# A change to a kernel

A Trainium2 kernel in raw Bass. Each change is traced through the code before it is run; then its result is given, and at the end why.

## The inputs

From the reference program:

~~~python
kernel_name = 'mk_recurrent_d2_jaxref_r8_09d4a2'
~~~

The reference program's inputs, by name, type and shape:

~~~text
L0_attn_x: float32 [1, 1024, 256]
L0_attn_wq: float32 [256, 16, 128]
L0_attn_wk: float32 [256, 16, 128]
L0_attn_wv: float32 [256, 16, 128]
L0_attn_wo: float32 [16, 128, 256]
L0_attn_q_scale: float32 [128]
L0_attn_k_scale: float32 [128]
L0_ffn_router_w: float32 [32, 256]
L0_ffn_e_bias: float32 [32]
L0_ffn_W_gate: float32 [32, 256, 128]
L0_ffn_W_up: float32 [32, 256, 128]
L0_ffn_W_down: float32 [32, 128, 256]
L0_ffn_shared_gate: float32 [256, 256]
L0_ffn_shared_up: float32 [256, 256]
L0_ffn_shared_down: float32 [256, 256]
L1_attn_Wq: float32 [256, 128]
L1_attn_Wk: float32 [256, 128]
L1_attn_Wkg1: float32 [256, 16]
L1_attn_Wkg2: float32 [16, 128]
L1_attn_bkg2: float32 [128]
L1_attn_Wv: float32 [256, 256]
L1_attn_Wg: float32 [256, 256]
L1_attn_bg: float32 [256]
L1_attn_Wo: float32 [256, 256]
L1_attn_ln1_w: float32 [256]
L1_attn_ln2_w: float32 [256]
L1_attn_W1: float32 [256, 704]
L1_attn_W3: float32 [256, 704]
L1_attn_W2: float32 [704, 256]
L1_ffn_router_w: float32 [256, 64]
L1_ffn_router_bias: float32 [64]
L1_ffn_wg: float32 [64, 256, 64]
L1_ffn_wu: float32 [64, 256, 64]
L1_ffn_wd: float32 [64, 64, 256]
L1_ffn_swg: float32 [2, 256, 256]
L1_ffn_swu: float32 [2, 256, 256]
L1_ffn_swd: float32 [2, 256, 256]
~~~

## The kernel

This version passes the check below. Parts that the changes do not touch are left out, as marked.

~~~python
import concourse.bass as bass
import numpy as np
from concourse import mybir
from contextlib import ExitStack
F32 = mybir.dt.float32
F16 = mybir.dt.float16
I32 = mybir.dt.int32
U32 = mybir.dt.uint32
ALU = mybir.AluOpType
ACT = mybir.ActivationFunctionType
AX = mybir.AxisListType
P = 128
# ... lines 13 to 16 left out
HALF = 512
# ... lines 18 to 21 left out
WSCALE = 64.0
E0, NG0, GE0, TKG0, K0, I0 = 32, 8, 4, 3, 4, 128
CAP = int(np.ceil(1.25 * T / E0))
# ... lines 25 to 31 left out
HID = 704
# ... lines 33 to 95 left out
def layer_norm(nc, env, tag, x, xn, xnT, interleaved=False, loads=None, side=None, stats=None,
               squares=None):
    sem, ident, psum = env["sem"], env["ident"], env["psum"]
    with ExitStack() as local:
# ... lines 100 to 109 left out
        with nc.Block() as block:
# ... lines 111 to 133 left out
            def _(act):
                act.wait_ge(var_ready, 1)
                act.activation(std[:, :], var[:, :], ACT.Sqrt).then_inc(std_ready, 1)
                for n in range(NT):
                    act.wait_ge(xT_ready, n + 1)
                    act.activation(xnT[:, :, n * P:(n + 1) * P],
                                   psum[:, n % 2, 0:D].rearrange("p (c t) -> p c t", c=DC),
                                   ACT.Copy).then_inc(evac_done, 1)
# ... lines 142 to 163 left out
def route0(nc, env, router_w, e_bias):
    sem, psum, ident = env["sem"], env["psum"], env["ident"]
# ... lines 166 to 168 left out
    with ExitStack() as local:
        def tmp(name, shape, dt=F32):
# ... lines 171 to 184 left out
        sg, up = tmp("sg", [P, 2, HALF]), tmp("up", [P, 2, HALF])
        w3_loaded = [sem(f"r0_w3_{i}") for i in range(3)]
        wT_ready, wT_done, gu_ready, silu_done, up_done, h_ready = (sem("r0_" + s) for s in ("wT", "wTd", "gu", "si", "up", "h"))
# ... lines 188 to 204 left out
        with nc.Block() as block:
# ... lines 206 to 213 left out
            def _(pe):
# ... lines 215 to 232 left out
                def shared_gate_up(step):
                    t, ic = step // IC, step % IC
                    if step >= 2:
                        pe.wait_ge(up_done, step - 1)
# ... lines 237 to 251 left out
                pe.wait_ge(up_done, 2 * IC)
# ... lines 253 to 272 left out
            def _(act):
                act.wait_ge(rwT_ready, 1)
                act.activation(rwT[:, :, :], turned, ACT.Copy).then_inc(rwT_done, 1)
                act.wait_ge(logits_ready, 1)
                act.activation(prob[:, :, :], logits, ACT.Sigmoid).then_inc(prob_ready, 1)
                for i in range(3):
                    act.wait_ge(wT_ready, i + 1)
                    act.activation(w3T[i][:, :, :], psum[:, i, :].rearrange("p (c x) -> p c x", c=2),
                                   ACT.Copy).then_inc(wT_done, 1)
                def weights_high(e):
                    act.wait_ge(env["expert_loaded"][e], 48)
                    act.activation(w_h[e][:, :, :], wf[e][:, :, :], ACT.Copy, scale=WSCALE).then_inc(w_high, 1)
                    act.wait_ge(w_high, 2 * e + 1)
                    act.activation(wf[e][:, :, :], wf[e][:, :, :], ACT.Copy, scale=WSCALE).then_inc(w_high, 1)
                for step in range(2 * IC):
                    act.wait_ge(gu_ready, step + 1)
                    if step >= 2:
                        act.wait_ge(h_ready, step - 1)
                    bank = 2 * (step % 2)
                    act.activation(sg[:, step % 2, :], psum[:, bank, :], ACT.Silu).then_inc(silu_done, 1)
                    act.activation(up[:, step % 2, :], psum[:, bank + 1, :], ACT.Copy).then_inc(up_done, 1)
# ... lines 294 to 296 left out
                for c in range(DC):
                    for k, (at, size) in enumerate(cuts):
                        bank = c * len(cuts) + k
                        act.wait_ge(gathered, bank + 1)
                        act.activation(xg_h[:, c, at:at + size], psum[:, bank, 0:size], ACT.Copy).then_inc(xg_done, 1)
            @block.gpsimd
            def _(pool):
                def weights_low(e):
                    pool.wait_ge(w_high, 2 * e + 2)
                    pool.tensor_tensor(w_l[e][:, :, :], wf[e][:, :, :], w_h[e][:, :, :], ALU.subtract).then_inc(w_ready, 1)
# ... lines 307 to 309 left out
                pool.tensor_tensor(xn_l[:, :, :], xn[:, :, :], xn_h[:, :, :], ALU.subtract).then_inc(xn_split, 1)
                for step in range(2 * IC):
                    t, ic = step // IC, step % IC
                    pool.wait_ge(silu_done, step + 1)
                    pool.wait_ge(up_done, step + 1)
                    pool.tensor_tensor(hT[:, ic, t * HALF:(t + 1) * HALF], up[:, step % 2, :], sg[:, step % 2, :],
                                       ALU.mult).then_inc(h_ready, 1)
# ... lines 317 to 374 left out
def experts0(nc, env):
    sem, psum, xg_h, xg_l, yT, wf, loaded = (env[k] for k in ("sem", "psum", "xg_h", "xg_l", "yT", "wf", "expert_loaded"))
    w_h, w_l, w_ready, xnT = (env[k] for k in ("w_h", "w_l", "w_ready", "xnT"))
    with ExitStack() as local:
        def tmp(name, shape, dt=F32):
            return local.enter_context(nc.sbuf_tensor("e0_" + name, shape, dt))
        BANKS = 4
        sg, hf = ([tmp(f"{n}{b}", [P, CAP]) for b in range(BANKS)] for n in ("sg", "hf"))
        h_h, h_l = ([tmp(f"{n}{b}", [P, CAP], F16) for b in range(BANKS)] for n in ("hh", "hl"))
        wh_ready, gu_ready, silu_done, h_ready, hh_ready, hl_ready, y_ready, y_done, x_high = (
# ... lines 385 to 394 left out
        with nc.Block() as block:
# ... lines 396 to 402 left out
            def _(pe):
                def gate_up(i, b):
                    pe.wait_ge(w_ready, EB * i + b + 1)
                    slots = bass.ds((EB * i + b) * CAP, CAP)
                    for j in range(2):
                        out = psum[:, b % BANKS, j * CAP:(j + 1) * CAP]
                        for c in range(DC):
                            wh, wl = w_h[b][:, DC * j + c, :], w_l[b][:, DC * j + c, :]
                            pe.matmul(out, wh, xg_h[:, c, slots], start=(c == 0), stop=False)
                            pe.matmul(out, wh, xg_l[:, c, slots], start=False, stop=False)
                            last = pe.matmul(out, wl, xg_h[:, c, slots], start=False, stop=(c == DC - 1))
                    last.then_inc(gu_ready, 1)
                def down(i, b):
                    pe.wait_ge(hl_ready, EB * i + b + 1)
# ... lines 417 to 426 left out
            def _(act):
                def silu(i, b):
                    act.wait_ge(gu_ready, EB * i + b + 1)
                    act.activation(sg[b % BANKS][:, :], psum[:, b % BANKS, 0:CAP], ACT.Silu,
                                   scale=1.0 / WSCALE).then_inc(silu_done, 1)
                def hidden_high(i, b):
                    act.wait_ge(h_ready, EB * i + b + 1)
                    act.activation(h_h[b % BANKS][:, :], hf[b % BANKS][:, :], ACT.Copy).then_inc(hh_ready, 1)
                def next_high(i, b):
                    act.wait_ge(y_ready, EB * i + b + 1)
                    act.wait_ge(loaded[b], 48 * i + 96)
                    act.activation(w_h[b][:, :, :], wf[b][:, :, :], ACT.Copy, scale=WSCALE).then_inc(wh_ready, 1)
                rounds(act, (0, silu, False), (3, next_high, True), (0, hidden_high, False))
            @block.vector
            def _(dve):
                def hidden(i, b):
                    dve.wait_ge(silu_done, EB * i + b + 1)
                    dve.scalar_tensor_tensor(hf[b % BANKS][:, :], psum[:, b % BANKS, CAP:2 * CAP], 1.0 / WSCALE,
                                             sg[b % BANKS][:, :], ALU.mult, ALU.mult).then_inc(h_ready, 1)
                def hidden_low(i, b):
                    dve.wait_ge(hh_ready, EB * i + b + 1)
                    dve.tensor_tensor(h_l[b % BANKS][:, :], hf[b % BANKS][:, :], h_h[b % BANKS][:, :],
                                      ALU.subtract).then_inc(hl_ready, 1)
                def outputs(i, b):
                    dve.wait_ge(y_ready, EB * i + b + 1)
                    dve.tensor_scalar(yT[:, :, bass.ds((EB * i + b) * CAP, CAP)],
                                      psum[:, BANKS + b % BANKS, 0:DC * CAP].rearrange("p (c s) -> p c s", c=DC),
                                      1.0 / WSCALE, None, ALU.mult).then_inc(y_done, 1)
                def next_low(i, b):
                    dve.wait_ge(wh_ready, EB * i + b + 1)
                    dve.scalar_tensor_tensor(w_l[b][:, :, :], wf[b][:, :, :], WSCALE, w_h[b][:, :, :],
                                             ALU.mult, ALU.subtract).then_inc(w_ready, 1)
                rounds(dve, (0, hidden, False), (3, next_low, True), (0, hidden_low, False), (3, outputs, False))
            @block.gpsimd
            def _(pool):
                high, low = env["xT_h"], env["xT_l"]
                pool.tensor_copy(high[:, :, :], xnT[:, :, :]).then_inc(x_high, 1)
                pool.wait_ge(x_high, 1)
                pool.tensor_tensor(low[:, :, :], xnT[:, :, :], high[:, :, :], ALU.subtract)
def combine0(nc, env):
    sem, psum, ident, ident16 = (env[k] for k in ("sem", "psum", "ident", "ident16"))
    member, yT, w_slot, gate0, hT, w3T = (env[k] for k in ("member", "yT", "w_slot", "gate0", "shared_hT", "shared_wT"))
    IC = IS // P
    with ExitStack() as local:
        def tmp(name, shape, dt=F32):
# ... lines 472 to 477 left out
        with nc.Block() as block:
# ... lines 479 to 528 left out
            def _(dve):
                for s in range(ST):
# ... lines 531 to 534 left out
                    dve.scalar_tensor_tensor(yw_l[:, s, :], psum[:, s % 2, 0:D], w_slot[:, s:s + 1], yw_h[:, s, :],
                                             ALU.mult, ALU.subtract).then_inc(yl_done, 1)
# ... lines 537 to 541 left out
        def tmp(name, shape, dt=F32):
# ... lines 543 to 565 left out
class HeadWeights:
# ... lines 567 to 578 left out
    def split(self, pool, t, b, loads):
        pool.wait_ge(self.w_loaded[b], 48 * loads)
        lift = self.lifts[:, 0:1].to_broadcast([P, DC * 3 * HD])
        flat, high, low = (x[b][:, :, :, :].rearrange("p c j d -> p (c j d)") for x in (self.wf, self.w_h, self.w_l))
        pool.tensor_tensor(high, flat, lift, ALU.mult).then_inc(self.w_high, 1)
# ... lines 584 to 586 left out
        pool.tensor_tensor(low, flat, high, ALU.subtract).then_inc(self.w_ready, 1)
# ... lines 588 to 590 left out
    def split_first(self, pool):
        pool.memset(self.lifts[:, 0:1], WSCALE).then_inc(self.lifts_ready, 1)
        pool.memset(self.lifts[:, 1:2], 1.0 / WSCALE).then_inc(self.lifts_ready, 1)
# ... lines 594 to 596 left out
class SplitWeights:
# ... lines 598 to 602 left out
    def __init__(self, nc, env, w, tmp):
# ... lines 604 to 611 left out
        self.high, self.scaled, self.ready = (sem("e1_" + s) for s in ("ph", "pc", "pr"))
# ... lines 613 to 663 left out
    def split(self, pool, k, b, uses):
        whole = self.wf[b][:, :]
        lift = self.lift.to_broadcast([P, self.WIDTH])
        high, low = self.halves[b][:, 0, :], self.halves[b][:, 1, :]
# ... lines 668 to 670 left out
        pool.tensor_tensor(high, whole, lift, ALU.mult).then_inc(self.high, 1)
        pool.wait_ge(self.high, k + 1)
        pool.tensor_tensor(whole, whole, lift, ALU.mult).then_inc(self.scaled, 1)
        pool.wait_ge(self.scaled, k + 1)
        pool.tensor_tensor(low, whole, high, ALU.subtract).then_inc(self.ready, 1)
# ... lines 676 to 697 left out
def attention0(nc, env, w):
    sem, psum, ident = env["sem"], env["psum"], env["ident"]
# ... lines 700 to 706 left out
    VB = 3
# ... lines 708 to 710 left out
    S_BANK, O_BANK, RING = 0, 6, (4, 5, 7)
# ... lines 712 to 748 left out
    with ExitStack() as local:
        def tmp(name, shape, dt=F32):
# ... lines 751 to 795 left out
        def high_outputs(act, t, g):
            act.wait_ge(of_ready, 2 * t + g + 1)
            act.activation(oT_h[:, bass.ds(t, 1), g * HALF:(g + 1) * HALF].rearrange("p o q -> p (o q)"), of[g][:, :],
                           ACT.Copy).then_inc(o_high, 1)
# ... lines 800 to 805 left out
        def low_outputs(dve, t, g):
            dve.wait_ge(o_high, 2 * t + g + 1)
            low, high = (x[:, bass.ds(t, 1), g * HALF:(g + 1) * HALF].rearrange("p o q -> p (o q)") for x in (oT_l, oT_h))
            dve.tensor_tensor(low, of[g][:, :], high, ALU.subtract).then_inc(o_low, 1)
# ... lines 810 to 819 left out
        with nc.Block() as block:
# ... lines 821 to 894 left out
            def _(pe):
                def wait_bank(t, unit):
                    mine, place = units(t), units(t).index(unit)
                    if place >= len(RING):
                        user = mine[place - len(RING)]
                        high, low = first_unit(t) + place - len(RING) + 1, first_low(t) + lows(mine[:place - len(RING) + 1])
                    else:
# ... lines 902 to 905 left out
                        user, high, low = past[at], first_unit(t) + place - len(RING) + 1, first_low(t) - lows(past[at + 1:])
                    if has_low(user):
                        pe.wait_ge(low_done, low)
                    else:
                        pe.wait_ge(high_done, high)
# ... lines 911 to 997 left out
            def _(act):
                def side(t, unit, r):
# ... lines 1000 to 1005 left out
                    if kind == "qk":
# ... lines 1007 to 1010 left out
                        act.activation(qk[:, two, :, :].rearrange("p n j d -> p (n j d)"), bank, ACT.Copy).then_inc(high_done, 1)
                    elif kind == "turn":
# ... lines 1013 to 1016 left out
                        act.activation(qkT_h[b][:, j, cols], bank, ACT.Copy, scale=qk_scale[:, j:j + 1]).then_inc(high_done, 1)
                    else:
# ... lines 1019 to 1021 left out
                        act.activation(v_h[v % VB][:, 4 * g:4 * g + 4, :].rearrange("p n d -> p (n d)"), bank, ACT.Copy,
                                       scale=1.0 / WSCALE).then_inc(high_done, 1)
# ... lines 1024 to 1032 left out
                def tile(t, m, h, r):
# ... lines 1034 to 1037 left out
                    act.activation(pT[g][:, 0, 4 * h:4 * h + 4, (m % 4) * P:(m % 4 + 1) * P],
                                   bank_of(r, unit).rearrange("p (k q) -> p k q", k=4), ACT.Copy, scale=PROB).then_inc(high_done, 1)
# ... lines 1040 to 1058 left out
            def _(dve):
# ... lines 1060 to 1069 left out
                def side(t, unit, r):
# ... lines 1071 to 1075 left out
                    if kind == "turn":
                        _, j, half = SIDE[s]
                        at = (slice(None), j, slice(half * HALF, (half + 1) * HALF))
                        dve.scalar_tensor_tensor(qkT_l[b][at], bank, qk_scale[:, j:j + 1], qkT_h[b][at],
                                                 ALU.mult, ALU.subtract).then_inc(low_done, 1)
                    else:
                        g = SIDE[s][1]
                        low, high = (x[v % VB][:, 4 * g:4 * g + 4, :].rearrange("p n d -> p (n d)") for x in (v_l, v_h))
                        dve.scalar_tensor_tensor(low, bank, 1.0 / WSCALE, high, ALU.mult, ALU.subtract).then_inc(low_done, 1)
# ... lines 1085 to 1090 left out
                def tile(t, m, h, r):
                    unit, g = ("tile", m, h), m // 4
                    dve.wait_ge(high_done, unit_count(t, unit))
                    high, low = (pT[g][:, part, 4 * h:4 * h + 4, (m % 4) * P:(m % 4 + 1) * P] for part in range(2))
                    dve.scalar_tensor_tensor(low, bank_of(r, unit).rearrange("p (k q) -> p k q", k=4), PROB, high,
                                             ALU.mult, ALU.subtract).then_inc(low_done, 1)
# ... lines 1097 to 1136 left out
class Router1:
    def __init__(self, nc, env, w, keep):
        sem, self.psum = env["sem"], env["psum"]
# ... lines 1140 to 1158 left out
    def work_buffers(self, tmp, xnT):
        self.xnT = xnT
        self.rw, self.bias = tmp("rw", [P, DC, E1]), tmp("bias", [P, E1])
        self.es, self.er = (tmp(n, [P, NT, E1 + 8]) for n in ("r1_es", "r1_er"))
        self.best, self.named = tmp("best", [P, NT, 8]), tmp("named", [P, NT, 8])
        self.shifted, self.top = tmp("shifted", [P, NT, E1]), tmp("top", [P, NT])
        self.sel16 = tmp("sel16", [P, NT, E1], F16)
        self.ones16, self.upper16 = tmp("ones16", [P, P], F16), tmp("upper16", [P, P], F16)
        self.ones, self.experts, self.row = tmp("ones", [P, E1]), tmp("experts", [OVER, E1]), tmp("row", [1, P])
        self.rank, self.reach = tmp("rank", [OVER, 1]), tmp("reach", [OVER, 1])
        self.upto = tmp("upto", [P, E1])
        self.extra, self.extra_upto, self.extra_before = (tmp(n, [P, E1]) for n in ("extra", "extra_upto", "extra_before"))
        self.mine, self.part = (tmp(n, [OVER, E1]) for n in ("mine", "part"))
        self.found = tmp("found", [OVER, 2])
# ... lines 1173 to 1237 left out
    def find_windows(self, dve):
        chain, some = self.chain, slice(0, OVER)
        start1 = self.start1[some, :]
        extra, extra_upto, before, mine, part = (
            x[:, :] for x in (self.extra, self.extra_upto, self.extra_before, self.mine, self.part))
# ... lines 1243 to 1247 left out
        chain(dve.tensor_tensor(before, extra_upto, extra, ALU.subtract))
        chain(dve.scalar_tensor_tensor(self.later[:, :], before, float(P), self.main_place[:, :], ALU.mult, ALU.subtract))
        extra_upto, before = self.extra_upto[some, :], self.extra_before[some, :]
# ... lines 1251 to 1260 left out
    def place_outputs(self, dve, chain, late, part):
        key, out_key, sel = self.key[:, :, :], self.out_key[:, :, :], self.sel[:, :, :]
        if part == 0:
            chain(dve.tensor_tensor(out_key, key, bcast(self.start1[:, :], 1, NT), ALU.subtract))
            chain(dve.tensor_scalar(late, out_key, float(P), None, ALU.is_ge))
            chain(dve.tensor_scalar(self.later[:, :], self.later[:, :], 1.0 - P, None, ALU.add))
        elif part == 1:
            chain(dve.tensor_tensor(late, late, bcast(self.later[:, :], 1, NT), ALU.mult))
            chain(dve.tensor_tensor(out_key, out_key, bcast(self.main_place[:, :], 1, NT), ALU.add))
        elif part == 2:
# ... lines 1271 to 1288 left out
class Shared1:
    QUARTERS = SH1 // P
    def __init__(self, nc, env, w, keep):
        sem = env["sem"]
        self.psum, self.xT_h, self.xT_l = env["psum"], env["xT_h"], env["xT_l"]
        self.source = env["split_rest"][:, :, SplitWeights.SHARED:]
        self.weights = keep("s1_w", [P, 2, self.QUARTERS, 3 * DC, P], F16)
# ... lines 1296 to 1315 stand in the diff
                pe.matmul(out, wh, self.xT_l[:, c, cols], start=False, stop=False)
# ... lines 1317 to 1338 stand in the diff
            pe.wait_ge(self.y_done, n - 3)
        half, cols = n // 4, slice((n % 4) * P, (n % 4 + 1) * P)
        out = self.psum[:, 4 + n % 4, 0:D]
        for q in range(self.QUARTERS):
            hh, hl = self.h_h[2 * q + half][:, cols], self.h_l[2 * q + half][:, cols]
# ... lines 1344 to 1346 left out
            last = pe.matmul(out, hh, wl, start=False, stop=(q == self.QUARTERS - 1))
        last.then_inc(self.y_ready, 1)
    def down_done(self, act, n, out):
        act.wait_ge(self.y_ready, n + 1)
        act.activation(out[:, n, :], self.psum[:, 4 + n % 4, 0:D], ACT.Copy, scale=1.0 / WSCALE).then_inc(self.y_done, 1)
class Blocks1:
    PAIRS = WINDOWS // 2
    EXTRA = OVER // 2
    WEIGHTS, ROWS, HIDDEN = 6, 4, 3
    def __init__(self, nc, env, router, xTs, weights, results):
        self.psum, self.table, self.xTs = env["psum"], router.table, xTs
# ... lines 1358 to 1364 left out
        (self.x_pool, self.x_dve, self.gu_ready, self.silu_ready, self.h_ready, self.hh_ready, self.hl_ready, self.y_ready,
# ... lines 1366 to 1369 left out
        self.sg, self.hf = ([weights(f"e1_{n}{b}", [P, P]) for b in range(self.HIDDEN)] for n in ("sg", "hf"))
        self.h_h, self.h_l = ([results(f"e1_{n}{b}", [P, P], F16) for b in range(self.HIDDEN)] for n in ("hh", "hl"))
# ... lines 1372 to 1408 left out
    def gate_up(self, pe, q):
        b, x, out = q % self.WEIGHTS, q % self.ROWS, self.gate_bank(q)
        pe.wait_ge(self.loaded[b], self.loads(q))
        pe.wait_ge(self.x_pool, q + 1)
        pe.wait_ge(self.x_dve, q + 1)
        if q >= 2:
            pe.wait_ge(self.h_ready, q - 1)
        for j in range(2):
            for c in range(DC):
                for part, (high_low, x_part) in enumerate(((0, 0), (0, 1), (1, 0))):
                    for e in range(2):
                        last = pe.matmul(out[self.rows_of(e), j * P:(j + 1) * P], self.gu[b][:, e, high_low, j, c, :],
                                         self.xw[x][:, e, x_part * DC + c, :], start=(c == 0 and part == 0),
                                         stop=(c == DC - 1 and part == 2))
        last.then_inc(self.gu_ready, 1)
    def down(self, pe, q):
        b, k = q % self.WEIGHTS, q % self.HIDDEN
        pe.wait_ge(self.hl_ready, q + 1)
        if q:
            pe.wait_ge(self.y_done, q)
        for part, (hidden, high_low) in enumerate(((self.h_h, 0), (self.h_h, 1), (self.h_l, 0))):
# ... lines 1430 to 1434 left out
    def silu(self, act, q):
        k = q % self.HIDDEN
        act.wait_ge(self.gu_ready, q + 1)
        if q >= self.HIDDEN:
            act.wait_ge(self.h_ready, q - self.HIDDEN + 1)
        act.activation(self.sg[k][:, :], self.gate_bank(q)[:, 0:P], ACT.Silu, scale=1.0 / WSCALE).then_inc(self.silu_ready, 1)
    def outputs(self, act, q):
# ... lines 1442 to 1447 left out
        act.activation(dst, self.psum[:, 2:4, 0:D], ACT.Copy, scale=1.0 / WSCALE).then_inc(self.y_done, 1)
# ... lines 1449 to 1460 left out
    def hidden(self, dve, q):
# ... lines 1462 to 1465 left out
        dve.scalar_tensor_tensor(self.hf[k][:, :], self.gate_bank(q)[:, P:2 * P], 1.0 / WSCALE, self.sg[k][:, :],
                                 ALU.mult, ALU.mult).then_inc(self.h_ready, 1)
        dve.wait_ge(self.h_ready, q + 1)
        dve.tensor_copy(self.h_h[k][:, :], self.hf[k][:, :]).then_inc(self.hh_ready, 1)
        dve.wait_ge(self.hh_ready, q + 1)
        dve.tensor_tensor(self.h_l[k][:, :], self.hf[k][:, :], self.h_h[k][:, :], ALU.subtract).then_inc(self.hl_ready, 1)
def gated_linear_attention(nc, env, w, out):
    sem, psum, ident, ident16, x = env["sem"], env["psum"], env["ident"], env["ident16"], env["x"]
# ... lines 1474 to 1479 left out
    def shelf(start, end):
        place = [int(start * 1024)]
        def put(name, shape, dt=F32):
            here, size = place[0], int(np.prod(shape[1:])) * SIZE[dt]
            place[0] = here + -(-size // 32) * 32
            assert place[0] <= end * 1024, (name, place[0])
            return nc.alloc_sbuf_tensor_at("g_" + name, shape, dt, offset=here)
        return put
    keep = shelf(194, 208)
# ... lines 1489 to 1494 left out
    masks_at = shelf(165, 171)
    fill_head_masks = head_masks(nc, env, lambda name, shape, dt: masks_at(name, shape, dt))
    spread, gather_h = env["spread"], env["gather_h"]
    weights_at = shelf(171, 182)
# ... lines 1499 to 1502 left out
    router.work_buffers(shelf(182, 194), xnT)
    first_at = shelf(208, 214)
# ... lines 1505 to 1511 left out
    kv, state, qs = ([at(57 + 8 * i + 4 * b, f"{n}{b}", [P, T]) for b in range(2)] for i, n in enumerate(("kv", "state", "qs")))
    silu_g, o, oT = at(81, "silu_g", [P, NT, D]), at(89, "o", [P, NT, D]), at(97, "oT", [P, 2, T])
    shared = Shared1(nc, env, w, shelf(105, 117))
    s1, mix = at(117, "s1", [P, NT, D]), at(125, "mix", [P, NT, D])
    xTs = at(25, "xTs", [P, 2 * DC, SLOTS1 + P], F16)
# ... lines 1517 to 1523 stand in the diff
    yg = at(25, "yg", [P, NT, K1, D])
    late_at = shelf(141, 175)
    hT_h, hT_l = (late_at("m_" + n, [P, FT, T], F16) for n in ("hTh", "hTl"))
    sg, hf = (late_at("m_" + n, [P, 2, HALF]) for n in ("sg", "hf"))
    prod = [late_at(f"m_prod{b}", [P, D]) for b in range(2)]
# ... lines 1529 to 1546 left out
    v_spread, kv_ready, st_ready, qs_ready, o_step, oT_done = (sem("g2_" + s) for s in ("v", "kv", "st", "qs", "o", "oT"))
# ... lines 1548 to 1564 left out
    with nc.Block() as block:
# ... lines 1566 to 1585 left out
        def _(pool):
# ... lines 1587 to 1593 left out
            for n in range(NT):
                high, low = (xhl[:, n, i * D:(i + 1) * D].rearrange("p (c q) -> p c q", c=DC) for i in range(2))
# ... lines 1596 to 1599 left out
                pool.tensor_copy(high, whole).then_inc(x_high, 1)
                pool.wait_ge(x_high, n + 1)
                pool.tensor_tensor(low, whole, high, ALU.subtract).then_inc(xhl_ready, 1)
# ... lines 1603 to 1607 left out
        def _(pe):
# ... lines 1609 to 1651 left out
            def spread_values(s):
                cv, dd = s // 8, s % 8
# ... lines 1654 to 1677 left out
            def gathered_step(s):
                cv, dd = s // 8, s % 8
# ... lines 1680 to 1684 left out
                for half in range(2):
                    last = pe.matmul(psum[:, 4 + 2 * cv + half, :], gather_h[:, dd, :],
                                     qs[s % 2][:, half * HALF:(half + 1) * HALF], start=(dd == 0), stop=(dd == 7))
# ... lines 1688 to 1716 left out
            for half in range(2):
                last = pe.matmul(psum[:, half, :], wg2[:, :], mid[:, half * HALF:(half + 1) * HALF], start=True, stop=True)
# ... lines 1719 to 1725 left out
            for s in range(STEPS):
                if s + 2 < STEPS:
                    spread_values(s + 2)
                if s == 2:
                    pe.wait_ge(router.table_ready, 3)
                    values(1, 6)
# ... lines 1732 to 1737 stand in the diff
                act.wait_ge(ms_done, n + 1)
                act.activation(inv[:, n:n + 1], ms[:, n:n + 1], ACT.Sqrt).then_inc(rt_done, 1)
            def turned(n):
                bank, cols = 4 + n % 2, slice(n * P, (n + 1) * P)
                src = psum[:, bank, 0:D].rearrange("p (c t) -> p c t", c=DC)
# ... lines 1743 to 1745 left out
                act.activation(env["xT_h"][:, :, cols], src, ACT.Copy).then_inc(xT_high, 1)
                act.activation(xnT[:, :, cols], src, ACT.Copy).then_inc(xnT_done, 1)
            def scaled(n):
                act.wait_ge(t_ready, 2 * n + 2)
                for c in range(DC):
                    last = act.activation(xT[:, c, n * P:(n + 1) * P], psum[:, scaled_bank(n), c * P:(c + 1) * P], ACT.Copy,
                                          scale=ln[:, 0, c:c + 1])
# ... lines 1753 to 1771 left out
            act.activation(mid[:, :], psum[0:G1, 0:2, :].rearrange("p a b -> p (a b)"), ACT.Copy).then_inc(mid_done, 1)
            act.wait_ge(q_ready, 1)
            act.activation(qT[:, :], two(2), ACT.Copy).then_inc(qk_done, 1)
# ... lines 1775 to 1778 left out
            act.activation(kT[:, :], two(4), ACT.Copy, scale=float(GV) ** -0.5).then_inc(qk_done, 1)
            router.exponentials(act)
            chain(act.activation(e[:, :], e[:, :], ACT.Exp, scale=-1.0))
            chain(act.activation(e[:, :], e[:, :], ACT.Ln, bias=1.0))
            act.wait_ge(v_ready, 1)
            act.activation(v_h[:, 0, :], two(2), ACT.Copy).then_inc(vh_done, 1)
            act.wait_ge(dve_done, 1)
            chain(act.activation(dec[:, :], z[:, :], ACT.Exp, scale=1.0 / GATE_NORM))
            act.wait_ge(v_ready, 2)
            act.activation(v_h[:, 1, :], two(6), ACT.Copy).then_inc(vh_done, 1)
            for g in range(NT // 2):
                act.wait_ge(g_ready, g + 1)
                act.activation(silu_g[:, 2 * g:2 * g + 2, :], psum[:, 6 + g % 2, :].rearrange("p (n d) -> p n d", n=2), ACT.Silu)\
                   .then_inc(g_done, 1)
# ... lines 1793 to 1798 stand in the diff
                cols = slice(n * P, (n + 1) * P)
                dve.wait_ge(xT_high, n + 1)
                dve.wait_ge(xnT_done, n + 1)
                dve.tensor_tensor(env["xT_l"][:, :, cols], psum[:, 4 + n % 2, 0:D].rearrange("p (c t) -> p c t", c=DC),
                                  env["xT_h"][:, :, cols], ALU.subtract).then_inc(xT_low, 1)
            def gate(n):
# ... lines 1805 to 1807 left out
                dve.scalar_tensor_tensor(gated[n % 2][:, :], psum[:, n % 4, 0:D], 1.0 / WSCALE, gate0[:, n, :],
# ... lines 1809 to 1819 left out
            def normed(n):
# ... lines 1821 to 1824 left out
                dve.tensor_scalar(xn[:, n, :], x[:, n, :], mv[:, n, 0:1], ln_inv[:, one],
                                  ALU.subtract, ALU.mult).then_inc(xn_ready, 1)
# ... lines 1827 to 1838 left out
            def values_low(cv, bank):
                dve.wait_ge(vh_done, cv + 1)
                dve.tensor_tensor(v_l[:, cv, :], two(bank), v_h[:, cv, :], ALU.subtract).then_inc(v_free, 1)
            for n in range(NT + 2):
                if n == LATE_HALF:
                    last_low(dve)
                if n < NT:
                    gate(n)
# ... lines 1847 to 1859 left out
            dve.scalar_tensor_tensor(z[:, :], z[:, :], 0.0, e[:, :], ALU.min, ALU.subtract).then_inc(dve_done, 1)
# ... lines 1861 to 1893 left out
    PAIRS, SHARED_HALVES = blocks.PAIRS, 2 * shared.QUARTERS
# ... lines 1895 to 1907 left out
    with nc.Block() as block:
        @block.vector
        def _(dve):
# ... lines 1911 to 1926 left out
            def side(q):
# ... lines 1928 to 1943 left out
                elif 8 <= q < 12:
                    router.place_outputs(dve, chain, equal[:, :, :], q - 8)
                elif 13 <= q < 15:
                    router.mix(dve, chain, q - 13)
                elif 15 <= q < 15 + K1:
                    router.share_out(dve, chain, equal[:, :, :], share, q - 15)
                elif PRODUCT + 1 <= q < PRODUCT + 1 + NT // 2:
                    for n in range(2 * (q - PRODUCT - 1), 2 * (q - PRODUCT)):
                        add_residual(n)
                elif q == DOWN + 3:
                    dve.wait_ge(squares_done[1], NT)
                    dve.tensor_scalar(ms[:, :], ms[:, :], 1.0 / D, RMS_EPS1, ALU.mult, ALU.add).then_inc(ms2_done, 1)
                elif q == DOWN + 5:
# ... lines 1957 to 1959 left out
                elif DOWN + 5 < q < TURN2:
                    for n in range(NT * (q - DOWN - 6) // 3, NT * (q - DOWN - 5) // 3):
                        normed(n)
                elif TURN2 + 1 <= q < TURN2 + 1 + NT:
# ... lines 1964 to 1969 left out
            for q in range(PAIRS):
                blocks.hidden(dve, q)
# ... lines 1972 to 1976 left out
        def _(sp):
# ... lines 1978 to 1983 left out
            for q in range((ROW_BLOCKS - ROW_BUFFERS) // 2, PAIRS):
# ... lines 1985 to 1987 left out
                if q == MLP_AT:
                    sp.wait_ge(y_ready, NT)
                    sp.wait_ge(shared.hl_ready, SHARED_HALVES)
                    sp.wait_ge(dve_done, counts["shares"])
                    sp.dma_start(mlp[:, :, :], env["split_rest"][:, :, SplitWeights.W1:SplitWeights.SHARED]).then_inc(mlp_loaded, 16)
        @block.gpsimd
        def _(pool):
            pool.memset(xTs[:, :, SLOTS1:], 0.0).then_inc(tail_done, 1)
# ... lines 1996 to 2006 stand in the diff
            def out_turned(n):
                act.wait_ge(t3_ready, n + 1)
                act.activation(o[:, n, :].rearrange("p (h c d) -> p c d h", c=2, d=8),
                               psum[:, 4 + n % 2, 0:D].rearrange("p (c d h) -> p c d h", c=2, d=8), ACT.Copy).then_inc(o_done, 1)
            def turned(i):
# ... lines 2012 to 2014 left out
            def gated_turned(n):
                act.wait_ge(t_ready, n + 1)
                act.activation(ogT[:, :, tokens_of(n)], psum[:, 4 + n % 4, 0:D].rearrange("p (c t) -> p c t", c=DC),
                               ACT.Copy).then_inc(evac, 1)
            def high(n):
                act.wait_ge(t2_ready, n + 1)
                for c in range(DC):
                    last = act.activation(x2T_h[:, c, tokens_of(n)], psum[:, 4 + n % 4, c * P:(c + 1) * P], ACT.Copy,
# ... lines 2023 to 2032 stand in the diff
                if q == 5:
                    act.wait_ge(dve_done, 5)
                    act.activation(std[:, :], var[:, :], ACT.Sqrt).then_inc(rt_done, 1)
                if TURN_OUT + 1 <= q < TURN_OUT + 1 + NT // 2:
                    for n in range(2 * (q - TURN_OUT - 1), 2 * (q - TURN_OUT)):
# ... lines 2038 to 2042 left out
                if DOWN + 1 <= q < DOWN + 1 + NT:
                    shared.down_done(act, q - DOWN - 1, mix)
# ... lines 2045 to 2049 left out
                if TURN2 + 1 <= q < TURN2 + 1 + NT:
                    high(q - TURN2 - 1)
# ... lines 2052 to 2054 left out
            for q in range(2):
                blocks.silu(act, q)
            for q in range(PAIRS):
                if q + 2 < PAIRS:
                    blocks.silu(act, q + 2)
# ... lines 2060 to 2065 left out
        def _(pe):
            def turn_state(n):
                if n >= 2:
                    pe.wait_ge(o_done, n - 1)
                for cv in range(2):
                    last = pe.transpose(psum[:, 4 + n % 2, cv * P:(cv + 1) * P], oT[:, cv, tokens_of(n)], ident[:, :])
# ... lines 2072 to 2097 left out
            def turn_normed(n):
                pe.wait_ge(x2r_ready, n + 1)
                if n >= 4:
                    pe.wait_ge(x2_low, n - 3)
                for c in range(DC):
# ... lines 2103 to 2115 stand in the diff
                        pe.wait_ge(shared.up_done, SHARED_HALVES)
                    for n in range(2 * (q - TURN_OUT), 2 * (q - TURN_OUT) + 2):
                        turn_gated(n)
                if PRODUCT <= q < DOWN:
                    if q == PRODUCT:
# ... lines 2121 to 2123 left out
                if DOWN <= q < DOWN + NT:
                    if q == DOWN:
                        pe.wait_ge(s_done, NT)
                    shared.down(pe, q - DOWN)
                if TURN2 <= q < TURN2 + NT:
# ... lines 2129 to 2134 stand in the diff
                turn_rows(2 * n + 1)
            for q in range(2):
                blocks.gate_up(pe, q)
            for q in range(PAIRS):
                if q + 2 < PAIRS:
                    blocks.gate_up(pe, q + 2)
# ... lines 2141 to 2150 left out
    gu_ready, silu_done, h_ready, hh_ready, hl_ready, y_ready, y_done = (
        sem("m1_" + s) for s in ("gu", "si", "h", "hh", "hl", "y", "yd"))
    with nc.Block() as block:
# ... lines 2154 to 2168 left out
        def _(pe):
            def weights_of(part):
                whole, up, down = mlp[:, part, :], DC * HID, 2 * DC * HID
                return (whole[:, 0:up].rearrange("p (c n) -> p c n", c=DC), whole[:, up:down].rearrange("p (c n) -> p c n", c=DC),
# ... lines 2173 to 2175 left out
            for s, (f, half) in enumerate(steps):
                rows = min(P, HID - f * P)
                if s >= 2:
                    pe.wait_ge(h_ready, s - 1)
                hidden, cols = slice(f * P, f * P + rows), slice(half * HALF, (half + 1) * HALF)
                for j, (wh, wl) in enumerate(((w1_h, w1_l), (w3_h, w3_l))):
                    out = psum[0:rows, 2 * (s % 2) + j, :]
                    for c in range(DC):
                        pe.matmul(out, wh[:, c, hidden], x2T_h[:, c, cols], start=(c == 0), stop=False)
                        pe.matmul(out, wh[:, c, hidden], x2T_l[:, c, cols], start=False, stop=False)
                        last = pe.matmul(out, wl[:, c, hidden], x2T_h[:, c, cols], start=False, stop=(c == DC - 1))
                last.then_inc(gu_ready, 1)
            pe.wait_ge(hl_ready, len(steps) - 1)
            for n in range(NT):
                if n == NT // 2:
                    pe.wait_ge(hl_ready, len(steps))
# ... lines 2192 to 2202 left out
        def _(act):
            def silu(s, rows):
                act.wait_ge(gu_ready, s + 1)
                if s >= 2:
                    act.wait_ge(h_ready, s - 1)
                act.activation(sg[0:rows, s % 2, :], psum[0:rows, 2 * (s % 2), :], ACT.Silu,
                               scale=1.0 / WSCALE).then_inc(silu_done, 1)
            for s, (f, half) in enumerate(steps):
                rows = min(P, HID - f * P)
                silu(s, rows)
                act.wait_ge(h_ready, s + 1)
                act.activation(hT_h[0:rows, f, half * HALF:(half + 1) * HALF], hf[0:rows, s % 2, :],
                               ACT.Copy).then_inc(hh_ready, 1)
            act.wait_ge(mixed, NT * K1)
            for n in range(NT):
                act.activation(mix[:, n, :], mix[:, n, :], ACT.Silu).then_inc(gate_ready, 1)
        @block.vector
        def _(dve):
# ... lines 2221 to 2229 left out
            for s, (f, half) in enumerate(steps):
                rows, cols = min(P, HID - f * P), slice(half * HALF, (half + 1) * HALF)
                dve.wait_ge(silu_done, s + 1)
                if s >= 2:
                    dve.wait_ge(hl_ready, s - 1)
                dve.scalar_tensor_tensor(hf[0:rows, s % 2, :], psum[0:rows, 2 * (s % 2) + 1, :], 1.0 / WSCALE,
                                         sg[0:rows, s % 2, :], ALU.mult, ALU.mult).then_inc(h_ready, 1)
                dve.wait_ge(hh_ready, s + 1)
                dve.tensor_tensor(hT_l[0:rows, f, cols], hf[0:rows, s % 2, :], hT_h[0:rows, f, cols],
                                  ALU.subtract).then_inc(hl_ready, 1)
# ... lines 2240 to 2263 left out
def program(nc, w, out):
    with ExitStack() as ctx:
# ... lines 2266 to 2272 left out
        env["psum"] = ctx.enter_context(nc.psum_tensor("psum", [P, 8, HALF], F32))
# ... lines 2274 to 2284 left out
        with ExitStack() as layer0:
# ... lines 2286 to 2290 left out
            with ExitStack() as norm:
                env["xn"] = norm.enter_context(nc.sbuf_tensor("xn0", [P, NT, D], F32))
                env["xnT"] = xnT = norm.enter_context(nc.sbuf_tensor("xnT0", [P, DC, T], F32))
# ... lines 2294 to 2325 left out
~~~

## The check

Each version is built for the chip and then run in the instruction-level simulator with its race detector on. The run must end, and the outputs must be finite and agree with the reference within bounds. A version can fail by a data race, a semaphore race, a deadlock, NaN or inf, wrong values, a read of memory that it has not written, or a refusal by the build. The simulator fills memory that was never written with NaN and refuses most reads of bytes that still belong to an earlier tile.

## Change 1, to the kernel above

~~~diff
--- before.py
+++ after.py
@@ -1296,20 +1296,29 @@
         self.loaded = sem("s1_ld")
         (self.gu_ready, self.silu_done, self.up_done, self.h_ready, self.hh_ready, self.hl_ready, self.y_ready, self.y_done) = (
             sem("s1_" + s) for s in ("gu", "si", "up", "h", "hh", "hl", "y", "yd"))
-    def work_buffers(self, hidden, tmp):
+    def work_buffers(self, hidden, tmp, early):
+        self.early_sg, self.early_up = ([early(f"s1_e{n}{k}", [P, HALF]) for k in range(self.QUARTERS)] for n in ("sg", "up"))
         self.h_h, self.h_l = ([hidden(f"s1_h{x}{k}", [P, HALF], F16) for k in range(2 * self.QUARTERS)] for x in "hl")
         self.sg, self.up = ([tmp(f"s1_{n}{b}", [P, HALF]) for b in range(2)] for n in ("sg", "up"))
     def load(self, sp):
         sp.dma_start(self.weights[:, :, :, :, :].rearrange("p a q c f -> p a (q c f)"), self.source).then_inc(self.loaded, 16)
+    def early(self, k):
+        return k < len(self.early_sg)
+    def banks(self, k):
+        return 4 if self.early(k) else 4 + 2 * (k % 2)
+    def buffers(self, k):
+        return (self.early_sg[k], self.early_up[k]) if self.early(k) else (self.sg[k % 2], self.up[k % 2])
     def gate_up(self, pe, k):
         q, half = k // 2, k % 2
         if k == 0:
             pe.wait_ge(self.loaded, 16)
-        if k >= 2:
+        if self.early(k) and k:
+            pe.wait_ge(self.up_done, k)
+        elif k >= len(self.early_sg) + 2:
             pe.wait_ge(self.up_done, k - 1)
         cols = slice(half * HALF, (half + 1) * HALF)
         for j in range(2):
-            out = self.psum[:, 4 + 2 * half + j, :]
+            out = self.psum[:, self.banks(k) + j, :]
             for c in range(DC):
                 wh, wl = (self.weights[:, part, q, DC * j + c, :] for part in range(2))
                 pe.matmul(out, wh, self.xT_h[:, c, cols], start=(c == 0), stop=False)
@@ -1317,22 +1326,23 @@
                 last = pe.matmul(out, wl, self.xT_h[:, c, cols], start=False, stop=(c == DC - 1))
         last.then_inc(self.gu_ready, 1)
     def silu(self, act, k):
-        half = k % 2
+        gate, (sg, up) = self.banks(k), self.buffers(k)
         act.wait_ge(self.gu_ready, k + 1)
-        if k >= 2:
+        if k >= len(self.early_sg) + 2:
             act.wait_ge(self.hl_ready, k - 1)
-        act.activation(self.sg[half][:, :], self.psum[:, 4 + 2 * half, :], ACT.Silu, scale=1.0 / WSCALE).then_inc(self.silu_done, 1)
-        act.activation(self.up[half][:, :], self.psum[:, 5 + 2 * half, :], ACT.Copy, scale=1.0 / WSCALE).then_inc(self.up_done, 1)
+        act.activation(sg[:, :], self.psum[:, gate, :], ACT.Silu, scale=1.0 / WSCALE).then_inc(self.silu_done, 1)
+        act.activation(up[:, :], self.psum[:, gate + 1, :], ACT.Copy, scale=1.0 / WSCALE).then_inc(self.up_done, 1)
     def hidden(self, pool, k):
+        sg, up = self.buffers(k)
         pool.wait_ge(self.silu_done, k + 1)
         pool.wait_ge(self.up_done, k + 1)
-        pool.tensor_tensor(self.up[k % 2][:, :], self.sg[k % 2][:, :], self.up[k % 2][:, :], ALU.mult).then_inc(self.h_ready, 1)
+        pool.tensor_tensor(up[:, :], sg[:, :], up[:, :], ALU.mult).then_inc(self.h_ready, 1)
     def high(self, act, k):
         act.wait_ge(self.h_ready, k + 1)
-        act.activation(self.h_h[k][:, :], self.up[k % 2][:, :], ACT.Copy).then_inc(self.hh_ready, 1)
+        act.activation(self.h_h[k][:, :], self.buffers(k)[1][:, :], ACT.Copy).then_inc(self.hh_ready, 1)
     def low(self, pool, k):
         pool.wait_ge(self.hh_ready, k + 1)
-        pool.tensor_tensor(self.h_l[k][:, :], self.up[k % 2][:, :], self.h_h[k][:, :], ALU.subtract).then_inc(self.hl_ready, 1)
+        pool.tensor_tensor(self.h_l[k][:, :], self.buffers(k)[1][:, :], self.h_h[k][:, :], ALU.subtract).then_inc(self.hl_ready, 1)
     def down(self, pe, n):
         pe.wait_ge(self.hl_ready, 2 * self.QUARTERS)
         if n >= 4:
@@ -1517,7 +1527,8 @@
     ROW_BUFFERS = 8
     rows = [at(141 + 2 * b, f"rows{b}", [P, 2, 2 * D], F16) for b in range(ROW_BUFFERS)]
     ogT, equal, wo = at(66, "ogT", [P, DC, T]), at(74, "equal", [P, NT, E1]), at(76, "wo", [P, DC, D])
-    shared.work_buffers(shelf(141, 157), shelf(58, 66))
+    shared.work_buffers(shelf(141, 157), shelf(58, 66), shelf(117, 133))
+    EARLY = shared.QUARTERS
     x2r, x2T_h, x2T_l = at(97, "x2r", [P, NT, D]), at(81, "x2T_h", [P, DC, T], F16), at(85, "x2T_l", [P, DC, T], F16)
     blocks = Blocks1(nc, env, router, xTs, shelf(165, 194), shelf(208, 224))
     mlp = at(58, "mlp", [P, 2, SplitWeights.SHARED - SplitWeights.W1], F16)
@@ -1732,6 +1743,10 @@
                 if 4 <= s < 4 + NT // 2:
                     gates(s - 4)
                 gathered_step(s)
+                if s >= 9 and s % 2 and (s - 9) // 2 < EARLY:
+                    if s == 9:
+                        pe.wait_ge(oT_done, 1)
+                    shared.gate_up(pe, (s - 9) // 2)
         @block.scalar
         def _(act):
             def root(n):
@@ -1793,6 +1808,9 @@
             for cv in range(2):
                 act.wait_ge(o_step, 8 * (cv + 1))
                 act.activation(oT[:, cv, :], two(4 + 2 * cv), ACT.Copy).then_inc(oT_done, 1)
+                if cv == 0:
+                    for k in range(EARLY):
+                        shared.silu(act, k)
         @block.vector
         def _(dve):
             def low(n):
@@ -1996,11 +2014,11 @@
             wait_sorted(pool)
             for q in range(PAIRS):
                 blocks.copy_rows(pool, q, 0, blocks.x_pool)
-                k, odd = (q - 6) // 2, q % 2
-                if 0 <= k < SHARED_HALVES:
-                    if odd:
+                for k in range(SHARED_HALVES):
+                    if q == (4 + k if k < EARLY else 7 + 2 * (k - EARLY)):
                         shared.low(pool, k)
-                    else:
+                for k in range(SHARED_HALVES):
+                    if q == (k if k < EARLY else 5 + 2 * (k - EARLY)):
                         shared.hidden(pool, k)
         @block.scalar
         def _(act):
@@ -2023,10 +2041,11 @@
                                           scale=ln[:, 1, c:c + 1])
                 last.then_inc(x2_high, 1)
             def side(q):
-                if q % 2 and q // 2 < SHARED_HALVES:
-                    shared.silu(act, q // 2)
-                if q % 2 == 0 and 0 <= q // 2 - 1 < SHARED_HALVES:
-                    shared.high(act, q // 2 - 1)
+                if q % 2 and q // 2 < SHARED_HALVES - EARLY:
+                    shared.silu(act, EARLY + q // 2)
+                for k in range(SHARED_HALVES):
+                    if q == (k if k < EARLY else 3 + 2 * (k - EARLY)):
+                        shared.high(act, k)
                 if q == 3:
                     act.wait_ge(dve_done, 3)
                     act.activation(big[:, :, :], oh, ACT.Square).then_inc(sq_done, 1)
@@ -2103,13 +2122,13 @@
                     last = pe.transpose(psum[:, 4 + n % 4, c * P:(c + 1) * P], x2r[:, n, c * P:(c + 1) * P], ident[:, :])
                 last.then_inc(t2_ready, 1)
             def side(q):
-                if q % 2 == 0 and q // 2 < SHARED_HALVES:
+                if q % 2 == 0 and q // 2 < SHARED_HALVES - EARLY:
                     if q == 0:
                         pe.wait_ge(o_done, NT)
                     if q == 2:
                         pe.wait_ge(rows_act, ROW_BLOCKS // 2)
                         pe.wait_ge(rows_dve, ROW_BLOCKS // 2)
-                    shared.gate_up(pe, q // 2)
+                    shared.gate_up(pe, EARLY + q // 2)
                 if TURN_OUT <= q < PRODUCT:
                     if q == TURN_OUT:
                         pe.wait_ge(og_ready, 1)
@@ -2129,6 +2148,7 @@
                     if q == TURN2:
                         pe.wait_ge(shared.y_done, NT)
                     turn_normed(q - TURN2)
+            pe.wait_ge(shared.up_done, EARLY)
             for n in range(NT):
                 turn_state(n)
                 turn_rows(2 * n)
~~~

### Trace

1. Hunks in order.
 - `Shared1.work_buffers` gains `early_sg` and `early_up`, QUARTERS buffers each, [P, 512] F32. New helpers `early`, `banks` and `buffers` appear.
 - `gate_up` changes its bank and its wait on `up_done`; `silu`, `hidden`, `high` and `low` take buffers from the helpers.
 - The caller passes `shelf(117, 133)` and sets `EARLY = shared.QUARTERS`.
 - The first block's PE loop calls `shared.gate_up` at odd s from 9; its ScalarE calls `shared.silu` after the first `oT` copy.
 - In the second block the Pool, ScalarE and PE schedules are renumbered, and PE first waits `up_done` for EARLY.

2. Sizes. `s1_w` is [P, 2, QUARTERS, 3·DC, P] F16 in `shelf(105, 117)`. With DC = 2 that is 3072 bytes per quarter, so at most 4 quarters fit in 12288 bytes. The hidden shelf agrees: 2·2·4 buffers of 1024 bytes are 16384 bytes, exactly 141 to 157. With QUARTERS = 4, EARLY is 4 and SHARED_HALVES is 8. The new shelf holds 8 buffers of 2048 bytes = 16384 bytes, and 117·1024 + 16384 = 133·1024, so `assert place[0] <= end * 1024` holds with equality.

3. Names. `early` is a parameter inside `work_buffers` and a method on the class; the attributes are `early_sg` and `early_up`, so nothing shadows the method. Tensor names `s1_esg0` and the like differ from `s1_sg0`. The operands are SBUF F32 for Pool and PSUM to SBUF for ScalarE, which are legal forms.

4. PSUM in the first block. `gathered_step` writes bank `4 + 2 * cv + half`: banks 4 and 5 for s = 0..7, banks 6 and 7 for s = 8..15. Does the early gate disturb an open group? At s = 9, PE waits `oT_done` 1, which ScalarE raises after copying `two(4)`, itself behind `o_step` 8. Banks 4 and 5 are then evacuated. `gates` runs at s = 4..7 on banks 6 and 7. The calls are k = 0 at s = 9, k = 1 at 11, k = 2 at 13, k = 3 at 15. The cv = 1 groups stay in banks 6 and 7, so `start` clears none of their bits. The banks of `spread_values` are left out.

5. Reuse of banks 4 and 5. k = 1 waits `up_done` 1, k = 2 waits 2, k = 3 waits 3. ScalarE raises `up_done` on the second of its two reads, bank 5, after the bank 4 read on its FIFO queue. Each early k owns its buffer, so no buffer wait is missing.

6. Could the first block hang? ScalarE after cv = 0 waits `gu_ready` 1 to 4, then handles cv = 1. PE at s = 15 needs only `up_done` 3 from that queue, and printed `gathered_step` work needs no later ScalarE instruction. The chain gate 0, silu 0, gate 1 and so on advances. PE also waits `loaded` 16; where `load(sp)` is issued is left out. If it sat in the second block this would stall, but no printed line puts it there.

7. Are `xT_h` and `xT_l` complete? ScalarE writes `xT_h` and DVE writes `xT_l` from bank `4 + n % 2`. PE later fills `two(4)` for `kT`, which needs those banks drained; that wait is left out. ScalarE's own `xT_high` writes precede the `oT_done` that PE waits on.

8. Second block, start. PE waits `up_done` 4 before `turn_state` writes bank `4 + n % 2`, so silu 3's reads are over. At q = 0, after `o_done` NT, gate 4 uses banks 4 and 5; at q = 2, after `rows_act` and `rows_dve`, gate 5 uses 6 and 7. Gate 6 at q = 4 waits `up_done` 5, and gate 7 at q = 6 waits 6. Both match the former bank user.

9. Pool order by hand. hidden 0..3 at q = 0..3; low 0..2 at q = 4..6, with hidden 4 at q = 5; q = 7 does low 3, low 4, then hidden 5; q = 9 does low 5, hidden 6; q = 11 does low 6, hidden 7; q = 13 does low 7. Both counts rise in order of k. ScalarE: high 0..2 at q = 0..2; q = 3 does silu 5, high 3, high 4; q = 5 does silu 6, high 5; q = 7 does silu 7, high 6; q = 9 does high 7. The increments keep their order.

10. Cycle hunt. high 4 on ScalarE at q = 3 waits for hidden 4 on Pool at q = 5. Pool gets there through low 0 and low 1, which need high 0 and high 1, and hidden 4, which needs silu 4 at ScalarE q = 1. `copy_rows` up to pair 5 has `ROWS` = 4 buffers, so its reuse points at pairs 0 and 1, whose gates PE issues before its loop. silu 6 at q = 5 waits `hl_ready` 5, that is low 4 at Pool q = 7, needing high 4 at ScalarE q = 3. ScalarE leads Pool by at most two trips, where the old schedule (high 0 at q = 2, hidden 0 at q = 6) led by four. The late Pool work looks back four trips. No cycle appears.

11. `h_h` is now written at ScalarE q = 0, and it lies at 141, over `rows`. Are the rows still read? PE issues all `turn_rows` in its prologue, before `blocks.gate_up(pe, 0)`; the Trainium skill on the TensorEngine says matmuls start and complete in program order. ScalarE has passed `blocks.silu(act, 0)`, waiting `gu_ready` 1, before any high. That orders the reads ahead of the writes. `h_l` follows through `hh_ready`.

12. Overlap at 117 to 133 with `s1` and `mix`. `mix` is written by `down_done` after `y_ready`, behind PE's `hl_ready` 8, so `early_up` is finished. The writer of `s1` is left out; at `TURN_OUT` PE waits `up_done` 8. silu 7 itself waits `hl_ready` 6, which follows hidden 0 to 3 on Pool, so `early_sg` is dead there. The place of `big`, written at q = 3, and of some of the first block's own temporaries are not printed; if `big` lay on 125 to 133, low 2 and low 3 would still be reading. No printed line places it there.

13. Later shared buffers. `sg[0]` and `up[0]` go k = 4 then k = 6; silu 6 waits `hl_ready` 5, after hidden 4, high 4 and low 4. k = 5 and k = 7 pair likewise with `hl_ready` 6. `down` still waits 8.

14. Weighing: no printed line yields a fault. The riskiest new access is the early gate in banks 4 and 5 during the recurrence, closed by `pe.wait_ge(oT_done, 1)`; the residual risk is an unseen tenant of 117 to 133, which would show as a data race, a refused read or bad data, or a late weight load, which would hang. The forecast is a pass.

Verdict before the run: it passes the check (chance of passing: 71 in 100).

### Result

The version passed the check. It also gave the right result on a Trainium2 chip.

## Why change 1 passed

A near version deadlocked:

~~~text
DeadlockException: Deadlock detected!
simulate(): machine quiescent with 47 timeline(s) still parked — deadlock:
  core 0 I-12244: parked on SemWait { wait: SyncWait { sync_type: semaphore, id: 104, ant_name: Some("g4_rt"), wait_mode: sem_ge_imm, wait_value: Some(1), wait_reg: None }, receive_overhead_ns: 7 }
  core 0 I-13427: parked on SemWait { wait: SyncWait { sync_type: semaphore, id: 182, ant_name: Some("e1_y"), wait_mode: sem_ge_imm, wait_value: Some(8), wait_reg: None }, receive_overhead_ns: 0 }
[cut]
~~~

From that version to this one:

~~~diff
--- before.py
+++ after.py
@@ -2015,9 +2015,9 @@
             for q in range(PAIRS):
                 blocks.copy_rows(pool, q, 0, blocks.x_pool)
-                k, odd = (q - 6) // 2, q % 2
-                if 0 <= k < SHARED_HALVES:
-                    if odd:
+                for k in range(SHARED_HALVES):
+                    if q == (4 + k if k < EARLY else 7 + 2 * (k - EARLY)):
                         shared.low(pool, k)
-                    else:
+                for k in range(SHARED_HALVES):
+                    if q == (k if k < EARLY else 5 + 2 * (k - EARLY)):
                         shared.hidden(pool, k)
         @block.scalar
@@ -2044,6 +2044,7 @@
                 if q % 2 and q // 2 < SHARED_HALVES - EARLY:
                     shared.silu(act, EARLY + q // 2)
-                if q % 2 == 0 and 0 <= q // 2 - 1 < SHARED_HALVES:
-                    shared.high(act, q // 2 - 1)
+                for k in range(SHARED_HALVES):
+                    if q == (k if k < EARLY else 3 + 2 * (k - EARLY)):
+                        shared.high(act, k)
                 if q == 3:
                     act.wait_ge(dve_done, 3)
~~~

The easiest place to break was the wait in `silu`: `act.wait_ge(self.hl_ready, k - 1)` for k >= 6 (with `QUARTERS` = 4). On ScalarE, `shared.silu(act, EARLY + q // 2)` issues silu 6 at q = 5, so it needs low 4.

In the near version, high k stood at q = 2 + 2k, so high 4 stood at q = 10 on the same ScalarE queue. low 4 waits `hh_ready` 5 from that high. silu 6 therefore waits on an instruction queued behind it, which no schedule can meet. hidden 4 and low 4 on Pool also stood at q = 14 and 15.

Here `3 + 2 * (k - EARLY)` puts high 4 at q = 3, and Pool runs hidden 4 at q = 5 and low 4 at q = 7. high 4 precedes silu 6.

The message shows a wait on `g4_rt`, likely the `rt_done` that ScalarE raises in the same `side(5)` after silu. It also shows `e1_y` short of 8, likely blocks starved by the stopped ScalarE. The parked silu itself is not among the printed lines.

The deciding rule is a count in the code plus the skill's statement that ScalarE's queue is strict FIFO.

The trace in hindsight. Step 10 decided it: silu 6 at q = 5 needs low 4 at Pool q = 7, "needing high 4 at ScalarE q = 3". Recounted, the order is right. Step 2 infers `QUARTERS` = 4 from shelf sizes. Step 4 left the banks of `spread_values` open, step 6 the place of `load(sp)`, step 7 the drain before `kT`, and step 12 the place of `big`. The passing run removes the hang doubt of step 6. In the simulator it also shows no race or bad read from the tenants of 117 to 133, and the chip run gave the right result.

To carry over. When some steps of a pipeline move to an earlier block and the rest are renumbered on one in-order engine queue, check for each buffer-reuse wait that the same engine's instruction which leads to it is issued earlier on that queue.
